# A change to a kernel

A Trainium2 kernel in raw Bass. Each change is traced through the code before it is run; then its result is given, and at the end why.

## The inputs

From the reference program:

~~~python
kernel_name = 'mk_gnn_resnorm_d4_gnn_r8_9eb4a3'
~~~

The reference program's inputs, by name, type and shape:

~~~text
x: float32 [6250, 64]
src: int32 [200000]
dst: int32 [200000]
edge_attr_64: float32 [200000, 64]
edge_weight: float32 [200000]
L0_gnn_W: float32 [4, 64, 64]
L0_gnn_b: float32 [64]
L1_gnn_u: float32 [32, 64]
L1_gnn_W1: float32 [256, 64]
L1_gnn_b1: float32 [64]
L1_gnn_W2: float32 [192, 64]
L1_gnn_b2: float32 [64]
L2_gnn_gamma: float32 [1]
L3_gnn_W: float32 [64, 64]
L3_gnn_b: float32 [64]
L3_gnn_gamma: float32 [64]
L3_gnn_beta: float32 [64]
L3_gnn_alpha: float32 [64]
~~~

## The kernel

This version passes the check below. Parts that the changes do not touch are left out, as marked.

~~~python
import concourse.bass as bass
from concourse import mybir
from contextlib import ExitStack
NODES, D, EDGES = 6250, 64, 200000
P = 128
CHUNKS = 8
SLAB = CHUNKS * P
HALF_SLAB = SLAB // 2
RING = 4
SLABS = -(-EDGES // (SLAB * RING)) * RING
TURNS = SLABS // RING
COLS = SLABS * CHUNKS
TURNED = -(-COLS // P)
NP = 6400
# ... lines 15 to 21 left out
GROUP = 5
KEYS = GROUP * HI
WCOLS = LO + 1
WIDE = P
GROUPS = NODES // GROUP
SPAN = 10
ROWS = GROUPS // SPAN
SETS = SPAN
QUAD = 2
BLOCKS = GROUPS // QUAD
BATCH = 5
UNIT = 2 * QUAD
UNITS = -(-GROUPS // UNIT)
# ... lines 35 to 37 left out
TABLE = BATCH + 1 + SPAN
HOTS = QUAD * 3 * LO
WEIGHTS = QUAD * 3 * WCOLS
def products_of(pairs):
    return pairs * HOTS + QUAD * (P - LO)
def planes_of(pairs):
    return products_of(pairs) + pairs * WEIGHTS
KCOLS = COLS + 2 * QUAD
PAIRS = UNITS * UNIT // QUAD
RECORD = 3
STREAM = 2
STREAMS = 25
WAYS = NODES // STREAMS
PARTS = (slice(0, HI // 2), slice(HI // 2, HI))
PER = WAYS // GROUP // QUAD
BATCHES = PER // BATCH
# ... lines 54 to 59 stand in the diff
HALF = 4 * PIECE
EIGHT = tuple((g * 8, min(NT, g * 8 + 8)) for g in range(-(-NT // 8)))
FOUR = tuple((q * 4, min(NT, q * 4 + 4)) for q in range(-(-NT // 4)))
FOUR_PAIRS = tuple((g * 4, min(NT // 2, g * 4 + 4)) for g in range(-(-NT // 8)))
MOST = P // 16 * 14
MASK = (1 << 22) - 1
EPS_LN, EPS_H = 1e-5, 1e-7
class Steps:
    def __init__(self):
        self.base = 0
    def stage(self, turns, *names):
        base, n = self.base, len(names)
        self.base += turns * n
# ... lines 73 to 78 left out
    def at(self, name):
        return self.nth[name]
# ... lines 81 to 87 left out
def gnn_kernel(nc, xT, src, dst, weight, eaT, consts, counts, small, mats, wide, gamma_h, out):
    BF16, F16 = mybir.dt.bfloat16, mybir.dt.float16
    F32, I32, I16 = mybir.dt.float32, mybir.dt.int32, mybir.dt.int16
# ... lines 91 to 94 left out
    ds = bass.ds
    ctx = ExitStack()
    with ctx:
        def sb(name, shape, dt=F32):
            return ctx.enter_context(nc.sbuf_tensor(name, shape, dt))
        def sem(name):
            return ctx.enter_context(nc.semaphore(name))
        X_full = sb("X", [P, NP])
        X = X_full[0:D, :]
        ACC_full = sb("ACC", [P, NP])
        ACC = ACC_full[0:D, :]
        T12 = sb("T12", [P, 2 * NP])
        T1_full = sb("T1", [P, NP])
        QW12 = T12[:, 0:WINDOWS * D].bitcast(BF16)
        QW3 = T1_full[:, 0:WINDOWS * D // 2].bitcast(BF16)
        NORM_full = sb("NORM", [P, NP])
        src_sb = sb("src_sb", [P, COLS], I32)
        rel = sb("rel", [P, COLS + 2 * CHUNKS])
        rel16 = sb("rel16", [P, COLS], I16)
        base_i = sb("base_i", [1, SLABS], I32)
        pos_i = sb("pos_i", [1, SLABS], I32)
        rounds_i = sb("rounds_i", [1, 1], I32)
        rounds_before = sb("rounds_before", [1, 1], I32)
        passes_before = sb("passes_before", [1, 1], I32)
        inexact_i = sb("inexact_i", [1, 1], I32)
# ... lines 120 to 123 left out
        idx = sb("idx", [P, RING, CHUNKS], I32)
# ... lines 125 to 133 left out
        def by_node(t, at, step=D):
# ... lines 135 to 137 left out
        XN, S2 = by_node(X_full, 0), by_node(X_full, NT * D)
# ... lines 139 to 141 left out
        HL, AGG, S1 = by_node(T1_full, NT * D), by_node(NORM_full, NT * D), by_node(T12, 6400)
        TT = T12[:, 0:2000].rearrange("p (k s n) -> p k s n", k=2, s=2)
        XT = T1_full[:, 0:NT // 2 * LO].rearrange("p (q n) -> p q n", n=LO)
        degrow = T12[0:1, 0:NODES]
        both = T12[0:LO, WINDOWS * D:WINDOWS * D + 2 * NT]
# ... lines 147 to 149 left out
        (n_sum, n_mean, n_var, n_std, n_s2, n_root, n_inv, n_time, n_mink, n_alpha, n_plus, n_arg, n_coef, n_back,
         n_u0, n_fac, n_clip, n_theta, n_exp, n_expm, n_sinhc, n_zc, n_poly, n_mask) = (T12[0:LO, 9600 + NT * i:9600 + NT * (i + 1)] for i in range(24))
        ONES, ONES3 = T1_full[:, NT * D:NT * D + P], T12[:, 10800:10800 + P]
        r_part, r_mean, r_sq, r_mu, r_neg, r_nmu, r_std, r_gain = (T1_full[0:LO, 3400 + D * i:3400 + D * (i + 1)] for i in range(8))
        s_space, s_mink, s_den, s_time, s_part, s_var, s_scale = (T1_full[0:LO, 4000 + i:4001 + i] for i in range(7))
        dst_i = WORK[:, 0:COLS].bitcast(I32)
# ... lines 156 to 160 left out
        bi = WORK[:, 5200:5200 + SLABS].bitcast(I32)
# ... lines 162 to 164 left out
        topi = WORK[:, 5602:5603].bitcast(I32)
        roundf = WORK[0:1, 5603:5604]
        lists = T12[:, 0:6 * KCOLS].rearrange("p (k c) -> p k c", k=6)
        key, key2, low, wa, wb, wc = (lists[:, k, 0:COLS] for k in range(6))
        starts, span_keys = (T12[:, a:a + 6 * SPAN].rearrange("p (u k) -> p u k", k=6) for a in (12464, 12528))
        sel_low, sel_col = T12[:, 12592:12602], T12[:, 12604:12614]
        quads = T12[:, 12616:12616 + QRING * 6 * QUAD // 2].bitcast(BF16).rearrange("p (s k t) -> p s k t", s=QRING, k=6)
        first_planes = T12[:, 9440:9440 + SLOTS * planes_of(UNIT // QUAD) // 2].bitcast(BF16).rearrange("p (s n) -> p s n", s=SLOTS)
        more_planes = X_full[:, 0:2 * SLOTS * planes_of(1) // 2].bitcast(BF16).rearrange("p (s n) -> p s n", s=2 * SLOTS)
        iota2 = X_full[:, 3072:3072 + P].bitcast(BF16).rearrange("p (n t) -> p n t", t=QUAD)
        firsts = NORM_full[:, 0:6 * PAIRS * QUAD // 2].bitcast(BF16).rearrange("p (w b k t) -> p w b k t", w=2, k=3, t=QUAD)
        firsts_at = firsts[:, :, 0:BLOCKS, :, :].rearrange("p w (a b) k t -> p b t w k a", b=BATCH)
        edge_rows = T1_full[:, 1000:1000 + TURNED * RECORD * P].rearrange("p (t e k) -> p t e k", t=TURNED, k=RECORD)
        ends = T12[:, 9440:9440 + 2 * 2 * RECORD * P].rearrange("p (s h e k) -> p s h e k", s=2, h=2, k=RECORD)
        got_rows = WORK[:, 0:SETS * RECORD * P].rearrange("p (q e k) -> p q e k", q=SETS, k=RECORD)
        met, met_too, met_last = WORK[:, 4800:4800 + 2 * P], WORK[:, 5056:5056 + 2 * P], WORK[:, 5312:5312 + P]
        back_no, one_no, group_row = WORK[:, 5440:5440 + P], WORK[:, 5830:5830 + P], WORK[:, 5960:5960 + LO]
        raw = WORK[:, 4000:4000 + 2 * 2 * LO].rearrange("p (s k n) -> p s k n", s=2, k=2)
        w_rest = WORK[:, 7968:7968 + LO]
        rg2 = T12[:, 11260:11300]
# ... lines 185 to 190 stand in the diff
        half_no = T12[:, 12170:12172]
# ... lines 192 to 198 stand in the diff
        kmax, kmin, mA, mB = (ACC_full[:, i * COLS:(i + 1) * COLS] for i in range(4))
        tri, one_sq, colno, farno = (T12[:, 11000:11128], T12[:, 11128:11256], NORM_full[:, 0:COLS], NORM_full[:, COLS:2 * COLS])
        rg = T12[:, 11300:11300 + 8 * SETS]
        g_lo, g_hi, g_n, g_off, g_group, g_first, g_last, g_small = (rg[:, i * SETS:(i + 1) * SETS] for i in range(8))
        lo_int, hi_int, start_int = (T12[:, a:a + SETS].bitcast(I32) for a in (11420, 11432, 11444))
        g_less, g_back = T12[:, 11456:11456 + SETS], T12[:, 11468:11468 + SETS]
        w_16 = WORK[:, 0:COLS // 2].bitcast(BF16)
        src_f = NORM_full[:, 2 * COLS:3 * COLS]
        src_t = NORM_full[:, 3 * COLS:4 * COLS].bitcast(I32)
        iota_f = WORK[:, 5700:5700 + WIDE]
        a_sb = T12[:, 0:STREAM * (WAYS * HI // 2)].bitcast(BF16).rearrange("p (s h d) -> p s h d", s=STREAM, h=HI)
        a_rows = T12[0:LO, 0:STREAM * (WAYS * HI // 2)].bitcast(BF16).rearrange("p (s n) -> p s n", s=STREAM)
        aw_sb = T12[:, 0:8 * HALF].rearrange("p (s n) -> p s n", s=8)
# ... lines 212 to 216 left out
        negj, e0c, one_c, eps_h = (sm[:, i:i + 1] for i in range(9, 13))
        mat = sb("mat", [P, 12 * D])
        W1d, W2c = (mat[0:D, i * D:(i + 1) * D] for i in (7, 10))
        W2b = mat[:, 9 * D:10 * D]
        W1c = sb("W1c", [P, P])
        W01, W23, WL3 = mat[:, 0:D], mat[:, 2 * D:3 * D], mat[:, 11 * D:12 * D]
        pqr = sb("pqr", [P, 3 * D])
        rowv = sb("rowv", [P, 7 * D])
        r_b0, r_c1, r_c2, r_b3, r_g3, r_be3, r_al3 = (rowv[0:LO, i * D:(i + 1) * D] for i in range(7))
        gam = sb("gam", [P, 1])
        banks = ctx.enter_context(nc.psum_tensor("banks", [P, 8, 512], F32))
        def slot_of(c):
            return c % (CHUNKS // 2) * 2 + c // (CHUNKS // 2)
# ... lines 230 to 236 stand in the diff
        qtable12 = nc.dram_tensor("qtable12", [NP, P], BF16).ap()
        qtable3 = nc.dram_tensor("qtable3", [NP, D], BF16).ap()
        rel_rows = nc.dram_tensor("rel_rows", [COLS + CHUNKS, P], I16).ap()
        loaded = sem("loaded")
        edges_step = sem("edges_step")
        vector_done, scalar_done, tensor_done = sem("vector_done"), sem("scalar_done"), sem("tensor_done")
        stage_done = sem("stage_done")
        round_set = sem("round_set")
        idx_ready = sem("idx_ready")
        slabs_begun = sem("slabs_begun")
        gathered = [sem(f"gathered{u}") for u in range(RING)]
        oh_ready = sem("oh_ready")
        windows_ready = sem("windows_ready")
# ... lines 250 to 264 left out
        tables_stored, tables_loaded = sem("tables_stored"), sem("tables_loaded")
# ... lines 266 to 282 left out
        block_loaded = [[sem(f"block_loaded{u}_{x}") for x in range(len(PARTS))] for u in range(STREAM)]
        block_used = sem("block_used")
        sums_taken = sem("sums_taken")
        rows_taken = sem("rows_taken")
        tile_used = sem("tile_used")
        sweep_copied = [sem(f"sweep_copied{e}") for e in range(2)]
        published, table_stored = sem("published"), sem("table_stored")
        p_stored = sem("p_stored")
        q_stored, q_loaded = sem("q_stored"), sem("q_loaded")
        at_setup = Steps().stage(1, "float", "pad", "negated", "slab_max", "all_max", "base_int", "base",
                                 "base_row", "base_float", "rel", "top", "all_top", "top_int", "round_count", "padded")
        at_range = Steps().stage(1, "src_f", "scaled", "whole", "hi_i", "hi", "low", "key", "far", "neg", "wa16", "rest_a", "wb16", "wc", "wb",
                                 "row_first", "group_first", "group_last", "farno", "starts0", "starts1", "colno", "iota2", "iota16", "back_no", "one_no", "group_row",
                                 "lanes", "lane", "half0", "half1", "sel_low", "sel_col", "positive",
# ... lines 297 to 303 stand in the diff
                     "mean space", "mean mink", "mean inverse", "mu", "one more", "den", "nmu", "product", "ip", "alpha", "plus", "square", "arg", "back", "coef", "far",
                     "u0", "u", "fac", "rest", "near", "away", "tangent", "u time", "norm2", "part norm", "var", "var inverse", "gain", "gained", "no time",
                     "mink u", "clip", "sinh", "theta inverse", "sinhc", "zc", "p0", "p1", "p2", "p3", "blend", "mask", "masked", "chosen", "out space", "cosh", "out")
        L2_SCALAR = ("moved1", "moved3", "moved5", "squared", "root", "abs", "nrm", "mean abs", "mean root", "arcroot", "ln", "squared u", "norm",
                     "squared v", "theta", "exp", "expm")
        v_order = Order(["sel", *[f"diag{k}" for k in range(7)], "u wide", "ones", "clipped", "plus", "roots",
                         "y0", "t0", "y1", "t1 scaled", "t1", "y2", "t2 scaled", "t2",
                         "ln0 xb", *[n for q in range(len(FOUR)) for n in [f"ln0 turned{q}"] + ([f"ln0 y{(q - 3) // 2}"] if q > 2 and q % 2 else [])],
                         *[f"ln0 y{g}" for g in range((len(FOUR) - 2) // 2, len(EIGHT))], *layer_norm_vector("ln0"),
                         *[f"{n}{q}" for q in range(NT // 2) for n in ("q", "r")], "q first", "q rest", "q second", "q third",
                         "ones nodes", "negone", "negtime", *[f"ln1 h{g}" for g in range(len(EIGHT))], "ln1 y", *layer_norm_vector("ln1"),
                         *[f"l2.{l} {n}" for l in range(2) for n in L2_VECTOR],
                         "ln2 y", *layer_norm_vector("ln2"), "y3", "ones again", "self", "agg self", "agg", "agg bias", "part3", "mu3", "sub3", "part sq3", "var3", "inverse3", "gain3",
# ... lines 317 to 326 left out
        def barrier(eng, n):
            eng.drain().then_inc(stage_done, 1)
            eng.wait_ge(stage_done, 5 * n)
        def of_nodes(a):
            return a.unsqueeze(2).to_broadcast([LO, NT, D])
        def of_features(r):
            return r.unsqueeze(1).to_broadcast([LO, NT, D])
        def tiles_of(bank, first, past):
            return banks[0:LO, bank, 0:(past - first) * D].rearrange("p (t f) -> p t f", f=D)
        def sides_of(g):
            n = min(NT // 2, 4 * g + 4) - 4 * g
            return banks[0:LO, g, 0:n * 2 * D].rearrange("p (t c f) -> p c t f", c=2, f=D)
        def load(eng, of, low, high):
            return nc.s_assert_within(eng.snap(eng.value_load(of) & MASK), low, high, skip_runtime_bounds_check_because="it was worked out within them")
        def loads(eng, of, low, high):
            _, values = nc.values_load_multi_w_load_instructions(of, engines=[eng.engine], min_val=low, max_val=high,
                                                                 skip_runtime_bounds_check_because="they were worked out within them")
# ... lines 344 to 351 stand in the diff
            return plane[:, h * HOTS + QUAD * 2 * LO:h * HOTS + QUAD * (2 * LO + P)].rearrange("p (n t) -> p t n", t=QUAD)
        def keys_view(plane, h):
            return plane[:, h * HOTS:h * HOTS + QUAD * 2 * P].rearrange("p (m j t) -> p t j m", j=2, t=QUAD)
        def before(eng, p, R):
            if PASSES[p] == "mlp":
                return load(eng, rounds_before[0:1, 0:1], 0, 3 * P), load(eng, passes_before[0:1, 0:1], 0, 3)
            return R * p, p
        def deg_nodes(i):
            return min(NODES, (i + 1) * DEG_GROUPS * GROUP) - i * DEG_GROUPS * GROUP
        def deg_cols(t, i):
            return t[:, i * DEG_GROUPS * GROUP:i * DEG_GROUPS * GROUP + deg_nodes(i)]
        def slab_no(RB, r, i, u):
            return (r + RB) * SLABS + i * RING + u
# ... lines 365 to 368 left out
        def inexact_of(eng):
            return load(eng, inexact_i[0:1, 0:1], 0, 1)
        block = ctx.enter_context(nc.Block())
        @block.sync
        def _(sp):
            for to, of in ((dst_i, dst), (src_sb[:], src), (w_in, weight), (cst[:], consts),
# ... lines 375 to 378 left out
                sp.dma_start(to, of).then_inc(loaded, 16)
# ... lines 380 to 383 left out
            def blocks_of_counts(k):
                def block_in(b, u):
                    for x, part in enumerate(PARTS):
                        sp.wait_ge(block_used, b * 2 + (k * STREAMS * 2 + x + 1))
                        sp.dma_start(a_sb[:, u, part, :], dense_c[ds(b * P, P), part.start * WAYS:part.stop * WAYS]
# ... lines 389 to 394 left out
            def rows_out(to, of, done):
                for first, past in ((0, MOST), (MOST, LO)):
                    sp.dma_start(to[0:NODES, :].rearrange("(t p) f -> p t f", p=LO)[first:past], of[first:past]).then_inc(done, 16)
            def plain_in(k):
                with sp.If(inexact > 0):
                    sp.wait_ge(vector_done, v_order.at(f"y{k}"))
                    rows_out(table, Y, table_stored)
                    sp.wait_ge(table_stored, 32 * (k + 1))
                with sp.Else():
                    blocks_of_counts(k)
            sp.wait_ge(rows_copied, TURNED)
            full = COLS // P
            sp.dma_start(rel_rows[0:full * P, :].rearrange("(t p) e -> p t e", p=P), turned[:, 0:full, :]).then_inc(rows_stored, 16)
            sp.dma_start(rel_rows[full * P:COLS, :], turned[0:COLS - full * P, full, :]).then_inc(rows_stored, 16)
            sp.dma_start(rel_rows[COLS:COLS + CHUNKS, :], turned[0:CHUNKS, 0, :]).then_inc(rows_stored, 16)
            sp.wait_ge(edges_copied, TURNED)
            sp.dma_start(edges_dram[0:full * P, :].rearrange("(t p) x -> p t x", p=P), edge_rows[:, 0:full, :, :].rearrange("p t e k -> p t (e k)")).then_inc(edges_stored, 16)
# ... lines 412 to 421 stand in the diff
            end()
            def batch_out(n, slot):
                sp.wait_ge(block_copied, n * BATCH + (BATCH + TURN))
                batch = dense_w[ds(n * (SPAN * KEYS), SPAN * KEYS), :].rearrange("(b k) l -> b k l", b=SPAN)
                for first, past in ((0, MOST), (MOST, LO)):
                    sp.dma_start(batch[:, 2 * first:2 * past, :].rearrange("b (m j) l -> m b (j l)", j=2),
                                 dense_out[first:past, slot, :, 1:1 + 2 * LO]).then_inc(batch_stored[slot], 16)
            def counts_block_out(b, slot):
                sp.wait_ge(block_copied, b * PER + (PER + TURN))
                sp.dma_start(dense_c[ds(b * P, P), :].rearrange("l (h d) -> l h d", d=WAYS), counts_out[slot]).then_inc(blocks_stored[slot], 16)
            sp.dma_start(dense_w[NODES * HI:(NODES + 3) * HI, :].rearrange("k l -> (k l)").rearrange("(p n) -> p n", p=LO), zeros[0:LO, 0:FILL]).then_inc(tails_stored, 16)
            tail = (NP - NODES) // 2
            sp.dma_start(qtable12[NODES:NP, :].rearrange("(p r) f -> p (r f)", r=2), zeros[0:tail, 0:P].bitcast(BF16)).then_inc(tails_stored, 16)
# ... lines 435 to 449 left out
            R = load(sp, rounds_i[0:1, 0:1], 1, P)
# ... lines 451 to 455 left out
            rows_out(table, PN, p_stored)
# ... lines 457 to 460 left out
            for to, of, n in ((QW12, qtable12, P), (QW3, qtable3, D)):
                row = of[0:P, :]
                windows = bass.AP(tensor=row.tensor, offset=row.offset, ap=[[n, P], [ALIGN * n, WINDOWS], [1, n]])
                sp.dma_start(to.rearrange("p (j f) -> p j f", f=n), windows).then_inc(q_loaded, 16)
            sp.wait_ge(p_stored, 32)
            end()
            def relT_in(row, u):
                sp.dma_start(relT[:, u % 2, :], rel_rows[ds(row * CHUNKS, CHUNKS), :].rearrange("(a c) e -> a (c e)", a=1).to_broadcast([P, SLAB]))\
                  .then_inc(relT_loaded[u % 2], 16)
            with sp.Fori(0, R) as r:
                with sp.Fori(0, TURNS) as i:
                    for u in range(RING):
                        sp.wait_ge(hotsT_ready, r * (SLABS + 1) + i * RING + (u + 1))
                        relT_in(i * RING + u, u)
                        for h in range(2):
                            sp.dma_start(ea_sb[h * D:(h + 1) * D, u % 2, :], eaT[ds(i * RING + u, 1), :, h * HALF_SLAB:(h + 1) * HALF_SLAB].rearrange("a f e -> f (a e)"))\
# ... lines 477 to 481 left out
            for l in range(2):
                def quarter_in(i, y, w):
# ... lines 484 to 486 left out
                    sp.dma_start(aw_sb[:, 4 * y + w, 0:past - first], rows_of[ds(i * (2 * LO) + y * LO, P), first:past]).then_inc(tile_loaded[4 * y + w], 16)
# ... lines 488 to 496 left out
            with sp.If(inexact > 0):
                sp.wait_ge(vector_done, v_order.at("y3"))
                rows_out(table, Y, table_stored)
                sp.wait_ge(table_stored, 32 * 4)
            with sp.Else():
# ... lines 502 to 506 left out
        @block.gpsimd
        def _(pool):
# ... lines 509 to 555 left out
            col = [pool.alloc_register(f"column{t}") for t in range(QUAD)]
            def take(s, b, deltas):
                slot = pool.snap(s & (QRING - 1), min_val=0, max_val=QRING - 1)
                at = []
                for t in range(QUAD):
                    pool.reg_alu(col[t], s + deltas[QUAD * b + t], COLS, ALU.min)
                    at.append(nc.s_assert_within(pool.snap(col[t]), 0, COLS, skip_runtime_bounds_check_because="a column is never before the first"))
                pool.wait_ge(more_products, s + 1)
                pool.sem_inc(quads_begun, 1)
                for t in range(QUAD):
                    last = nc.gpsimd.tensor_tensor(quads[:, ds(slot, 1), :, t].rearrange("p s k -> p (s k)"), lists[:, :, ds(at[t], 1)].rearrange("p k c -> p (k c)"),
                                                   starts[:, QUAD * b + t, :], ALU.subtract)
                last.then_inc(quad_taken, 1)
            with pool.Fori(0, ROWS) as i:
                row = loads(pool, rows_sb[0:1, ds(i * TABLE, TABLE)], -BLOCKS * COLS, BLOCKS * COLS)
                offs = [nc.s_assert_within(pool.snap(v & MASK), 0, BLOCKS * COLS, skip_runtime_bounds_check_because="they were worked out within them") for v in row[0:BATCH + 1]]
                pool.wait_ge(starts_set, i + 1)
                pool.sem_inc(spans_begun, 1)
                for b in range(BATCH):
                    with pool.If(offs[b + 1] > offs[b]):
                        with pool.Fori(offs[b], offs[b + 1]) as s:
                            take(s, b, row[BATCH + 1:])
                pool.wait_ge(quad_taken, offs[BATCH] + 1)
                nc.gpsimd.tensor_tensor(starts, starts, span_keys, ALU.add).then_inc(starts_set, 1)
            end()
            R = load(pool, rounds_i[0:1, 0:1], 1, P)
            def gathers(p):
                RB, _ = before(pool, p, R)
                with pool.Fori(0, R) as r:
                    with pool.Fori(0, TURNS) as i:
                        for u in range(RING):
                            pool.wait_ge(slabs_free, slab_no(RB, r, i, u) + 1)
                            nc.gpsimd.tensor_copy(idx[:, u, :], src_sb[:, ds((i * RING + u) * CHUNKS, CHUNKS)]).then_inc(idx_ready, 1)
                            pool.wait_ge(idx_ready, slab_no(RB, r, i, u) + 1)
                            pool.sem_inc(slabs_begun, 1)
                            for c in range(CHUNKS):
                                nc.gpsimd.indirect_dma_start(
                                    out=g_sb[:, u, c * D:(c + 1) * D], out_offset=None, in_=table,
                                    in_offset=bass.IndirectOffsetOnAxis(ap=idx[:, u, c:c + 1], axis=0)).then_inc(gathered[u], 16)
            def mlp_gathers():
                RB, _ = before(pool, 3, R)
                with pool.Fori(0, R) as r:
                    with pool.Fori(0, TURNS) as i:
                        for u in range(RING):
                            pool.wait_ge(idx_ready, slab_no(RB, r, i, u) + 1)
                            pool.sem_inc(slabs_begun, 1)
                            for c in range(CHUNKS):
                                nc.gpsimd.indirect_dma_start(
                                    out=g_sb[:, u, c * D:(c + 1) * D], out_offset=None, in_=table,
# ... lines 605 to 619 left out
        @block.vector
        def _(dve):
# ... lines 622 to 661 left out
            def ranges():
# ... lines 663 to 728 left out
                def columns_of(q):
# ... lines 730 to 744 left out
                    at(f"up{q}")
# ... lines 746 to 778 left out
                at("large")
                fin(V.scalar_tensor_tensor(g_hi, g_hi, -1.0, g_less, ALU.add, ALU.mult))
                at("more")
                fin(V.tensor_reduce(block_more, g_hi.rearrange("p (b t) -> p b t", t=QUAD), AX, ALU.max))
                fin(V.scalar_tensor_tensor(g_lo, g_small, float(FAR), g_lo, ALU.mult, ALU.add))
                at("block_more")
                fin(V.tensor_reduce(row_tot, block_more, AX, ALU.add))
                dve.wait_ge(rows_summed, 1)
                fin(V.tensor_copy(block_off[:, 0:1], banks[:, 0, 0:1]))
                for c in range(BATCH):
                    at(f"off{c}")
                    fin(V.tensor_tensor(block_off[:, c + 1:c + 2], block_off[:, c:c + 1], block_more[:, c:c + 1], ALU.add))
                at(f"off{BATCH}")
# ... lines 792 to 797 stand in the diff
                for q in range(SETS):
                    keys, w = raw[:, q % 2, 0, :], raw[:, q % 2, 1, :]
                    to = firsts_at[:, q // QUAD, q % QUAD, :, :, :]
                    step = lambda n: dve.wait_ge(firsts_step, q * 3 + n)
                    dve.wait_ge(firsts_copied, q + 1)
                    for j in range(2):
                        V.scalar_tensor_tensor(to[:, 0, j, :], keys, -float(KEYS * q + LO * j), group_row, ALU.add, ALU.subtract)
                    if q:
                        step(0)
                    V.tensor_tensor(w_rest, w, to[:, 1, 0, :], ALU.subtract).then_inc(firsts_step, 1)
                    step(1)
                    V.tensor_copy(to[:, 1, 1, :], w_rest).then_inc(firsts_step, 1)
                    step(2)
# ... lines 811 to 816 stand in the diff
                    V.memset(planes[:, :, pairs * HOTS:products_of(pairs)], 0.0)
                def one_hots(plane, pairs, keys):
                    return V.tensor_tensor(plane[:, 0:pairs * HOTS].rearrange("p (k n t) -> p k n t", n=LO, t=QUAD),
                                           iota2[:, 0:LO, :].unsqueeze(1).to_broadcast([P, 3 * pairs, LO, QUAD]),
                                           keys.unsqueeze(2).to_broadcast([P, 3 * pairs, LO, QUAD]), ALU.is_equal)
                def products(plane, pairs, h, weights):
                    first = products_of(pairs) + h * WEIGHTS
                    low = plane[:, h * HOTS + QUAD * 2 * LO:(h + 1) * HOTS].rearrange("p (n t) -> p n t", t=QUAD)
                    return V.tensor_tensor(plane[:, first:first + WEIGHTS].rearrange("p (k n t) -> p k n t", k=3, t=QUAD)[:, :, 0:LO, :],
                                           low.unsqueeze(1).to_broadcast([P, 3, LO, QUAD]),
                                           weights.unsqueeze(2).to_broadcast([P, 3, LO, QUAD]), ALU.mult)
                def quad_of(s):
                    return quads[:, ds(s & (QRING - 1), 1), :, :].rearrange("p s k t -> p (s k) t")
                def more_one_hots(s, x):
                    dve.wait_ge(quad_taken, s + 2)
                    dve.wait_ge(more_used, s + 1)
                    one_hots(more_planes[:, x, :], 1, quad_of(s)[:, 0:3, :]).then_inc(more_hots, 1)
                def more_weights(s, x):
                    dve.wait_ge(more_hots, s + 1)
                    products(more_planes[:, x, :], 1, 0, quad_of(s)[:, 3:6, :]).then_inc(more_products, 1)
                pairs = UNIT // QUAD
                def first_one_hots(u, v):
                    dve.wait_ge(first_used, u * pairs + pairs)
                    one_hots(first_planes[:, v, :], pairs, firsts[:, 0, ds(u * pairs, pairs), :, :].rearrange("p b k t -> p (b k) t")).then_inc(first_hots, 1)
                def first_weights(u, v):
                    dve.wait_ge(first_hots, u + 1)
                    for h in range(pairs):
                        products(first_planes[:, v, :], pairs, h, firsts[:, 1, ds(u * pairs + h, 1), :, :].rearrange("p b k t -> p (b k) t")).then_inc(first_products, 1)
                def mores(offs):
                    dve.wait_ge(more_used, offs[0] + SLOTS)
                    dve.sem_inc(mores_begun, 1)
# ... lines 848 to 871 stand in the diff
                V.memset(roff[:], 0.0).then_inc(round_set, 1)
                V.tensor_copy(pos_i[:], base_i[:]).then_inc(round_set, 1)
            def next_round():
                V.tensor_scalar(roff[:], roff[:], float(P), None, ALU.add).then_inc(round_set, 1)
                V.tensor_scalar(pos_i[:], pos_i[:], float(P), float(DUMP), ALU.add, ALU.min).then_inc(round_set, 1)
            def edge_pass(p, R):
                RB, PB = before(dve, p, R)
                begin_rounds()
                def one_hots(first, slot):
                    for c in range(CHUNKS):
                        last = V.tensor_scalar(oh[:, slot, c, :], iota, roff[:], rel[:, ds(first + c, 1)], ALU.add, ALU.is_equal)
                    last.then_inc(oh_ready, 1)
                with dve.Fori(0, R) as r:
                    dve.wait_ge(round_set, (RB + r) * 2 + (PB * 3 + 3))
                    one_hots(0, 0)
                    with dve.Fori(0, TURNS) as i:
                        for u in range(RING):
                            n = slab_no(RB, r, i, u)
                            pos = load(dve, pos_i[0:1, ds(i * RING + u, 1)], 0, DUMP)
# ... lines 891 to 893 left out
                            V.tensor_tensor(ACC[:, ds(pos, P)], ACC[:, ds(pos, P)], banks[0:D, u % 2, 0:P], ALU.add).then_inc(slabs_free, 1)
                    dve.wait_ge(oh_ready, one_hots_before(p, RB, R, r) + (SLABS + 1))
                    next_round()
            def mlp_pass(R):
                RB, PB = before(dve, 3, R)
# ... lines 899 to 902 left out
                with dve.Fori(0, R) as r:
                    def add_window(i, u, pos):
# ... lines 905 to 907 left out
                        V.tensor_tensor(ACC_full[:, ds(pos, P)], ACC_full[:, ds(pos, P)], banks[:, u % 2, 0:P], ALU.add).then_inc(slabs_free, 1)
# ... lines 909 to 912 left out
                    def turn(i, first, goes_on=True):
                        at = loads(dve, pos_i[0:1, 0:RING] if first == 0 else pos_i[0:1, ds(i * RING + (first - 1), RING + 1)], 0, DUMP)
                        for u in range(first, first + RING):
# ... lines 916 to 923 left out
                            V.tensor_tensor(hots[:, v, :, :, :],
                                            iota16[:, 1, :].rearrange("p (n t) -> p n t", t=2).unsqueeze(1).to_broadcast([P, CHUNKS // 2, P, 2]),
                                            rel16[:, ds((i * RING + u) * CHUNKS, CHUNKS)].rearrange("p (c t) -> p c t", t=2).unsqueeze(2).to_broadcast([P, CHUNKS // 2, P, 2]),
# ... lines 927 to 937 left out
                            if goes_on:
                                dve.wait_ge(parts_ready, m + 1)
                                V.tensor_copy(idx[:, w, :], src_sb[:, ds((i * RING + u + RING) * CHUNKS, CHUNKS)]).then_inc(idx_ready, 1)
# ... lines 941 to 947 left out
                    last, = loads(dve, pos_i[0:1, SLABS - 1:SLABS], 0, DUMP)
# ... lines 949 to 989 left out
            def plain_pass(k, no, R, acc):
# ... lines 991 to 997 left out
                with dve.Else():
# ... lines 999 to 1016 left out
            R = load(dve, rounds_i[0:1, 0:1], 1, P)
# ... lines 1018 to 1087 left out
            for l in range(2):
# ... lines 1089 to 1131 left out
                did_l("one more", V.tensor_scalar(s_time, r_mu[:, 0:1], 1.0, None, ALU.add))
                wl("one more")
# ... lines 1134 to 1245 left out
        @block.scalar
        def _(act):
# ... lines 1248 to 1264 left out
            for q in range(SETS):
# ... lines 1266 to 1270 left out
                to = firsts_at[:, q // QUAD, q % QUAD, :, :, :]
                C.activation(to[:, 0, 2, :], got[:, 1, :], ACT.Copy)
                C.activation(to[:, 1, 0, :], got[:, 2, :], ACT.Copy).then_inc(firsts_copied, 1)
            end()
            def batch(n, j, turn):
                nth, slot, b0 = j // BATCHES // 2, j // BATCHES % 2, j % 2
                for b in range(BATCH):
                    d = (j % BATCHES * BATCH + b) * QUAD * GROUP
# ... lines 1279 to 1282 left out
                    act.wait_ge(block_done, n * BATCH + (b + 1))
                    both = banks[0:LO, 2 * ((j * BATCH + b) % TURN):2 * ((j * BATCH + b) % TURN) + 2, :]
                    C.activation(dense_out[0:LO, b0, 2 * b:2 * b + 2, :], both[:, :, KEYS:KEYS + 2 * WCOLS], ACT.Copy)
                    C.activation(counts_out[slot][0:LO, :, d:d + QUAD * GROUP].rearrange("p h (g d) -> p h g d", g=QUAD), both[:, :, 0:KEYS].rearrange("p g (d h) -> p h g d", h=HI), ACT.Copy).then_inc(block_copied, 1)
                act.wait_ge(block_copied, n * BATCH + (BATCH + TURN))
                act.sem_inc(degs_begun, 1)
                C.activation(degp[0:LO, ds(n * SPAN, SPAN), :], dense_out[0:LO, b0, :, 0:2 * WCOLS:2 * WCOLS - 1], ACT.Copy).then_inc(degs_moved, 1)
# ... lines 1290 to 1296 left out
            R = load(act, rounds_i[0:1, 0:1], 1, P)
# ... lines 1298 to 1341 left out
            for l in range(2):
# ... lines 1343 to 1348 left out
                with act.Fori(0, NT // 2) as i:
                    for y in range(2):
                        act.wait_ge(tile_used, i * 8 + (4 * l * NT + 4 * y + 4))
                        C.activation(lt[:, y, :], (H if l else XN)[:, ds(i * 2 + y, 1), :], ACT.Copy).then_inc(rows_taken, 1)
# ... lines 1353 to 1399 left out
        @block.tensor
        def _(pe):
# ... lines 1402 to 1409 left out
            def edge_pass(p, R):
                RB, _ = before(pe, p, R)
# ... lines 1412 to 1422 left out
            def mlp_pass(R):
                pe.wait_ge(q_loaded, 32)
                RB, _ = before(pe, 3, R)
                def z_of(r, i, u, pos):
# ... lines 1427 to 1429 left out
                    for c in range(CHUNKS):
                        z, lhsT = z_sums[:, v, slot_of(c) * P:(slot_of(c) + 1) * P], hotsT[:, v, c * P:(c + 1) * P]
                        T.matmul(z, lhsT, QW12[:, ds(at * 2, P)], start=c in (0, 2), stop=False, skip_group_check=True)
                        T.matmul(z[:, 0:D], lhsT, QW3[:, ds(at, D)], start=False, stop=False, skip_group_check=True)
# ... lines 1434 to 1448 left out
                def turn(r, i, first):
                    at = loads(pe, pos_i[0:1, 0:RING] if first == 0 else pos_i[0:1, ds(i * RING + first, RING)], 0, DUMP)
# ... lines 1451 to 1480 left out
            def plain_pass(k, p, R):
# ... lines 1482 to 1488 left out
                with pe.Else():
                    counts_pass(k)
            def build_dense():
                def counts_of(plane, h, t, bank, begins):
                    T.matmul(banks[:, bank, 0:KEYS], lows_view(plane, h)[:, t, :], hots_view(plane, h)[:, t, :], start=begins, stop=False, skip_group_check=True)
                def weights_of(plane, pairs, h, t, bank):
                    for j in range(2):
                        for k in range(3):
                            first = products_of(pairs) + h * WEIGHTS + k * QUAD * WCOLS
                            to, past = KEYS + 1 + j * LO, first + QUAD * LO
                            low, high = (int(j == 0), int(j == 1)) if k == 2 else (0, 0)
                            last = T.matmul(banks[:, bank, to - low:to + LO + high], keys_view(plane, h)[:, t, j, :],
                                            plane[:, first - QUAD * low:past + QUAD * high].rearrange("p (n t) -> p t n", t=QUAD)[:, t, :],
# ... lines 1502 to 1512 left out
                def unit(u, v, blocks):
# ... lines 1514 to 1522 left out
                            last = weights_of(plane, UNIT // QUAD, h, t, UNIT * v + QUAD * h + t)
                        last.then_inc(first_used, 1)
                def close(bank):
                    T.matmul(banks[:, bank, 0:1], iota2[:, :, 0], none, start=False, stop=False, skip_group_check=True).then_inc(block_done, 1)
                def mores(v, offs):
                    with pe.If(offs[-1] > offs[0]):
                        for h, (begin, past) in enumerate(zip(offs, offs[1:])):
                            with pe.If(past > begin):
                                with pe.Fori(begin, past, 2) as s:
                                    more(s, 2 * h, UNIT * v + QUAD * h)
                                    with pe.If(past > s + 1):
                                        more(s + 1, 2 * h + 1, UNIT * v + QUAD * h)
                            close(UNIT * v + QUAD * h)
# ... lines 1536 to 1549 stand in the diff
                    for y in range(2):
                        pe.wait_ge(rows_taken, i * 2 + (l * NT + y + 1))
                        for h in range(2):
                            for c in range(2):
                                pe.wait_ge(tile_loaded[4 * y + 2 * h + c], i * 16 + (l * (NT // 2) + 1) * 16)
                            for j in range(4):
                                n = min(PIECE, SIDE - (4 * h + j) * PIECE)
                                last = [T.matmul(banks[c * D:(c + 1) * D, 4 * h + j, 0:n], lt[:, y, :], aw_sb[0:LO, 4 * y + 2 * h + c, j * PIECE:j * PIECE + n],
                                                 start=first and y == 0, stop=False, skip_group_check=True, tile_position=(0, c * D)) for c in range(2)]
                            for c in range(2):
                                last[c].then_inc(tile_used, 1)
                tiles(0, True)
                with pe.Fori(1, NT // 2) as i:
# ... lines 1563 to 1590 left out
            R = load(pe, rounds_i[0:1, 0:1], 1, P)
# ... lines 1592 to 1594 left out
            for i in range(DEG_STEPS):
# ... lines 1596 to 1598 left out
                to = banks[0:D, i % 4, 0:deg_nodes(i)].rearrange("p (g i) -> p i g", i=GROUP)
                v("sel")
                for n in range(GROUP):
                    for j in range(2):
                        last = T.matmul(to[:, n, :], sel[0:LO, n, j, :], degp[0:LO, i * DEG_GROUPS:i * DEG_GROUPS + groups, j],
# ... lines 1604 to 1606 left out
            for k in range(7):
                to = banks[:, 7, (k + 1) * D:(k + 2) * D]
                if k in (1, 2):
                    T.matmul(to, u_wide, (W1d, W2c)[k - 1], start=True, stop=False, skip_group_check=True)
                last = T.matmul(to, ones_wide, diags[:, k, :], start=k not in (1, 2), stop=True, skip_group_check=True)
# ... lines 1612 to 1637 left out
            def ln0_product(q):
# ... lines 1639 to 1643 left out
                for t in range(first, past):
                    to = banks[0:LO, 4 + g % 3, t % 8 * D:(t % 8 + 1) * D]
                    T.matmul(to, TT[:, 0, q % 2, (t - first) * LO:(t - first + 1) * LO], W01, start=True, stop=False, skip_group_check=True)
                    last = T.matmul(to, TT[:, 1, q % 2, (t - first) * LO:(t - first + 1) * LO], W23, start=False, stop=True, skip_group_check=True)
# ... lines 1648 to 1710 left out
def kernel(**inputs):
# ... lines 1712 to 1756 left out
    aps = {k: nc.dram_tensor("in_" + k, v.shape, mybir.dt.from_np(v.dtype), kind="ExternalInput").ap() for k, v in arrays.items()}
    out = nc.dram_tensor("out", (NODES, D), mybir.dt.float32, kind="ExternalOutput").ap()
# ... lines 1759 to 1761 left out
~~~

## The check

Each version is built for the chip and then run in the instruction-level simulator with its race detector on. The run must end, and the outputs must be finite and agree with the reference within bounds. A version can fail by a data race, a semaphore race, a deadlock, NaN or inf, wrong values, a read of memory that it has not written, or a refusal by the build. The simulator fills memory that was never written with NaN and refuses most reads of bytes that still belong to an earlier tile. The race detector takes semaphore waits and drains, with what follows from them, as order. Queue order serves between TensorE's matmuls and transposes, except in the row-tile case below; on another engine it does not order a compute instruction's write after an earlier compute instruction's read, whatever the distance. It also counts as data races, when nothing orders them, two engines on one PSUM bank and 32-partition quadrant, reads included; two matmuls from different row tiles of one tiling mode into one bank and quadrant; and two Pool instructions in which different Q7 cores both read or both write the same 16 partitions, the cores being counted from each operand's start partition. A wait on an engine's compute instruction covers its earlier compute instructions. Most reads of SBUF or PSUM bytes last written under another tensor's name are refused, padding included.

## Change 1, to the kernel above

~~~diff
--- before.py
+++ after.py
@@ -54,6 +54,7 @@
 DEG_GROUPS = 100
 DEG_STEPS = -(-GROUPS // DEG_GROUPS)
 FILL = 3 * HI
+WORD = 12
 EXACT = 256.0
 FAR = 4096
 SIDE, PIECE = NODES // 2, 391
@@ -185,6 +186,7 @@
         row_first, row_tot, row_off, g_all = (rg2[:, i:i + 1] for i in range(4))
         block_more, block_off = rg2[:, 4:9], rg2[:, 10:16]
         table_int = T12[:, 11400:11400 + TABLE].bitcast(I32)
+        steps_int = T12[:, 11480:11480 + BATCH].bitcast(I32)
         sel = T12[:, 11520:11520 + GROUP * 2 * D].rearrange("p (i j f) -> p i j f", i=GROUP, j=2)
         lanes = T12[:, 12200:12200 + P]
         turned = T1_full[:, 0:TURNED * P // 2].bitcast(I16).rearrange("p (t e) -> p t e", e=P)
@@ -192,7 +194,8 @@
         counts_out = [t[:, 0:HI * WAYS // 2].bitcast(BF16).rearrange("p (h d) -> p h d", h=HI) for t in (T1_full, ACC_full)]
         dense_out = WORK[:, 0:2 * SPAN * 2 * WCOLS].rearrange("p (s b n) -> p s b n", s=2, b=SPAN)
         rows_sb = X_full[0:1, 3500:3500 + P * TABLE].bitcast(I32)
-        offs_sb = X_full[0:1, 5600:5600 + P * BATCH].bitcast(I32)
+        steps_sb = X_full[0:1, 5600:5600 + P * BATCH].bitcast(I32)
+        words_sb = X_full[0:1, 3200:3200 + UNITS + 1].bitcast(I32)
         degp = NORM_full[:, NP - 2 * GROUPS:NP].rearrange("p (g j) -> p g j", j=2)
         zeros = WORK[:, 7900:7900 + FILL]
         none = WORK[:, 7900:7901].bitcast(BF16)[:, 0:1]
@@ -230,7 +233,7 @@
         z_sums = banks[:, 2:6, :].rearrange("p (s b) n -> p s (b n)", s=2)
         table = nc.dram_tensor("table", [NODES, D], F32).ap()
         rows_dram = nc.dram_tensor("rows", [P, TABLE], I32).ap()
-        offs_dram = nc.dram_tensor("offs", [P, BATCH], I32).ap()
+        steps_dram = nc.dram_tensor("steps", [P, BATCH], I32).ap()
         edges_dram = nc.dram_tensor("edges", [COLS, P * RECORD], F32).ap()
         dense_w = nc.dram_tensor("dense_w", [(NODES + 3) * HI, LO], F32).ap()
         dense_c = nc.dram_tensor("dense_c", [STREAMS * P, HI * WAYS], BF16).ap()
@@ -297,7 +300,7 @@
                                  *[n for q in range(SETS + 1) for n in ([f"{n}{q}" for n in ("below", "meets", "hi", "lo", "back", "from", "lo_int", "up", "hi_int")] if q < SETS else [])
                                    + ([f"{n}{q - 1}" for n in ("past", "members", "first", "last")] if q else [])],
                                  "offset", "columns", "span", "count", "small", "kept", "start", "start_int", "large", "more", "block_more", "base", "row_tot",
-                                 "off0", *[f"off{c}" for c in range(1, BATCH + 1)], "delta", "offs_int", "table")
+                                 "off0", *[f"off{c}" for c in range(1, BATCH + 1)], "delta", "offs_int", "table", "high steps")
         at_flag = Steps().stage(1, "most", "all_most", "many", "thrice", "passes", "inexact_int", "passes_int", "rounds")
         at_split = Steps().stage(4, *[f"{n}{x}" for x in range(len(PARTS)) for n in ("first", "rest", "second", "third")])
         L2_VECTOR = ("moved0", "moved2", "moved4", "moved6", "space", "inverse", "quotient", "twice", "time", "time2", "mink", "scale", "scaled", "part", "mean", "mean2",
@@ -344,8 +347,17 @@
             if low < 0:
                 return values
             return [nc.s_assert_within(eng.snap(v & MASK), low, high, skip_runtime_bounds_check_because="they were worked out within them") for v in values]
-        def offs_of(eng, block, n):
-            return loads(eng, offs_sb[0:1, ds(block, n)], 0, BLOCKS * COLS)
+        def bounded(eng, value):
+            return nc.s_assert_within(eng.snap(value & MASK), 0, BLOCKS * COLS, skip_runtime_bounds_check_because="steps are counted up to the last one")
+        def offs_of(eng, steps, unit, n):
+            _, words = nc.values_load_multi_w_load_instructions(words_sb[0:1, ds(unit, n)], engines=[eng.engine], min_val=0, max_val=COLS << WORD | COLS,
+                                                                skip_runtime_bounds_check_because="they were worked out within them")
+            offs = [bounded(eng, eng.snap(steps))]
+            for word in words:
+                offs.append(bounded(eng, offs[-1] + (word & (1 << WORD) - 1)))
+                offs.append(bounded(eng, offs[-1] + (word >> WORD)))
+            eng.reg_mov(steps, offs[-1])
+            return offs
         def hots_view(plane, h):
             return plane[:, h * HOTS:h * HOTS + QUAD * 2 * LO].rearrange("p (n t) -> p t n", t=QUAD)
         def lows_view(plane, h):
@@ -412,10 +424,10 @@
             sp.dma_start(edges_dram[full * P:COLS, :], edge_rows[0:COLS - full * P, full, :, :].rearrange("p e k -> p (e k)")).then_inc(edges_stored, 16)
             sp.wait_ge(range_step, at_range(0, "table"))
             sp.dma_start(rows_dram, table_int).then_inc(tables_stored, 16)
-            sp.dma_start(offs_dram, table_int[:, 0:BATCH]).then_inc(tables_stored, 16)
+            sp.dma_start(steps_dram, steps_int).then_inc(tables_stored, 16)
             sp.wait_ge(tables_stored, 32)
             sp.dma_start(rows_sb, rows_dram.rearrange("(a p) k -> a (p k)", a=1)).then_inc(tables_loaded, 16)
-            sp.dma_start(offs_sb, offs_dram.rearrange("(a p) k -> a (p k)", a=1)).then_inc(tables_loaded, 16)
+            sp.dma_start(steps_sb, steps_dram.rearrange("(a p) k -> a (p k)", a=1)).then_inc(tables_loaded, 16)
             sp.wait_ge(tables_loaded, 32)
             sp.wait_ge(edges_stored, 32)
             sp.wait_ge(rows_stored, 48)
@@ -792,6 +804,7 @@
                 fin(V.tensor_tensor(g_lo.rearrange("p (b t) -> p b t", t=QUAD), g_lo.rearrange("p (b t) -> p b t", t=QUAD),
                                     block_off[:, 0:BATCH].unsqueeze(2).to_broadcast([P, BATCH, QUAD]), ALU.subtract))
                 fin(V.tensor_copy(table_int[:, 0:BATCH + 1], block_off))
+                V.tensor_copy(steps_int, block_more)
                 at("delta")
                 fin(V.tensor_scalar(table_int[:, BATCH + 1:TABLE], g_lo, 1.0, None, ALU.add))
                 V.memset(firsts[:, :, BLOCKS:PAIRS, :, :], -1.0)
@@ -811,6 +824,10 @@
                     V.tensor_tensor(to[:, 1, 2, :], w_rest, to[:, 1, 1, :], ALU.subtract).then_inc(firsts_step, 1)
                 dve.wait_ge(firsts_step, 3 * SETS)
                 V.memset(zeros, 0.0)
+                dve.wait_ge(tables_loaded, 32)
+                fin(V.tensor_scalar(words_sb, steps_sb[:, 1:2 * (UNITS + 1):2], WORD, None, ALU.logical_shift_left))
+                at("high steps")
+                V.tensor_tensor(words_sb, words_sb, steps_sb[:, 0:2 * (UNITS + 1):2], ALU.bitwise_or)
             def build_dense():
                 for pairs, planes in ((UNIT // QUAD, first_planes), (1, more_planes)):
                     V.memset(planes[:, :, products_of(pairs):planes_of(pairs)].rearrange("p s (k n) -> p s k n", n=QUAD * WCOLS)[:, :, :, QUAD * LO:QUAD * WCOLS], 1.0)
@@ -848,24 +865,23 @@
                     for h, (begin, past) in enumerate(zip(offs, offs[1:])):
                         with dve.If(past > begin):
                             with dve.Fori(begin, past, 2) as s:
+                                more_one_hots(s, 2 * h)
+                                more_weights(s, 2 * h)
                                 with dve.If(past > s + 1):
-                                    for j in range(2):
-                                        more_one_hots(s + j, 2 * h + j)
-                                    for j in range(2):
-                                        more_weights(s + j, 2 * h + j)
-                                with dve.Else():
-                                    more_one_hots(s, 2 * h)
-                                    more_weights(s, 2 * h)
+                                    more_one_hots(s + 1, 2 * h + 1)
+                                    more_weights(s + 1, 2 * h + 1)
+                steps = dve.alloc_register("steps")
+                dve.reg_mov(steps, 0)
                 with dve.Fori(0, UNITS // 2) as i:
                     for v in range(2):
                         first_one_hots(i * 2 + v, v)
                         first_weights(i * 2 + v, v)
                         if v == 0:
-                            offs = offs_of(dve, i * 4, 5)
+                            offs = offs_of(dve, steps, i * 2, 2)
                         mores(offs[2 * v:2 * v + 3])
                 first_one_hots(dve.snap(UNITS - 1, min_val=0, max_val=UNITS - 1), 0)
                 first_weights(dve.snap(UNITS - 1, min_val=0, max_val=UNITS - 1), 0)
-                mores(offs_of(dve, BLOCKS - 1, 2))
+                mores(offs_of(dve, steps, UNITS - 1, 1)[0:2])
                 end()
             def begin_rounds():
                 V.memset(ACC_full[:], 0.0).then_inc(round_set, 1)
@@ -1536,14 +1552,16 @@
                     with pe.Else():
                         for h in range(len(offs) - 1):
                             close(UNIT * v + QUAD * h)
+                steps = pe.alloc_register("steps")
+                pe.reg_mov(steps, 0)
                 with pe.Fori(0, UNITS // 2) as i:
                     for v in range(2):
                         unit(i * 2 + v, v, 2)
                         if v == 0:
-                            offs = offs_of(pe, i * 4, 5)
+                            offs = offs_of(pe, steps, i * 2, 2)
                         mores(v, offs[2 * v:2 * v + 3])
                 unit(UNITS - 1, 0, 1)
-                mores(0, offs_of(pe, BLOCKS - 1, 2))
+                mores(0, offs_of(pe, steps, UNITS - 1, 1)[0:2])
                 end()
             def dense_pass(l):
                 def tiles(i, first):
~~~

### Trace

1. The diff, hunk by hunk.
- `WORD = 12` is added.
- `steps_int` is added at T12 columns 11480 to 11484, int32.
- `offs_sb` becomes `steps_sb`, X_full row 0 from 5600. `words_sb` is new, X_full row 0 from 3200, `UNITS + 1` words.
- `offs_dram` becomes `steps_dram`, still [P, BATCH].
- `at_range` gains a last name, "high steps".
- `offs_of` now loads packed words and keeps a running register `steps`. `bounded` is new.
- The sync queue stores `steps_int` and loads `steps_sb`, with `tables_stored` and `tables_loaded` unchanged in count.
- Vector copies `block_more` to `steps_int`, later waits `tables_loaded` 32, shifts and ORs into `words_sb`.
- In the vector `mores`, the two branches are merged, and the register is used.
- The tensor engine gets the same register form.

2. Constants. GROUPS = 6250/5 = 1250. BLOCKS = 625. UNIT = 4, so UNITS = ceil(1250/4) = 313. TABLE = 5 + 1 + 10 = 16. SLABS = ceil(200000/4096)*4 = 196, so COLS = 1568, below 4096. Two counts of 12 bits fit a word, and `COLS << WORD | COLS` is about 6.4 million, exact in int32.

3. `steps_int`, T12 11480:11485. Printed neighbours are `g_back` 11468:11478 and `sel` from 11520, so no printed overlap. Is it written before the DMA reads it? Its copy carries no increment, but the next `fin` (the "table" write) follows it on the same engine, and sync waits `at_range(0, "table")`. A wait on a later vector instruction covers the earlier one. `block_more` itself was waited by `at("block_more")`. This closes.

4. Step names. After `at(f"off{BATCH}")` the fins are delta (g_lo), offs_int (table copy) and table. The unfinned copy adds no count. The next fin is the shift, named "high steps", which `at("high steps")` awaits. Between them only `firsts_step` is incremented in the printed lines. The count agrees, and the in-place OR reads a shift result that has landed.

5. Shift and OR operands. `steps_sb[:, 1:628:2]` gives 314 elements, `steps_sb[:, 0:628:2]` also 314, and `words_sb` has 314. `steps_sb` has 640 words, so the slice is inside. The Trainium skill's raw-bit mode says logical shifts and bitwise operations are exact on the 32-bit lane. Element k holds block 2k low and block 2k+1 high, since row p, entry b is block 5p+b. The layout is right.

6. Does the vector wait on `tables_loaded` close a cycle? Sync needs `range_step` at "table", issued before vector reaches the wait, and its own two stores. The printed lines between show no dependence back. The full 32 means both loads landed, so both DMA writes precede the vector writes. No race here.

7. `offs_of` arithmetic. First trip: steps 0, words 0 and 1, offs = [0, s0, s0+s1, s0+s1+s2, s0+s1+s2+s3]. The slices `[0:3]` and `[2:5]` match blocks 0,1 and 2,3. Trip 155: i*2 = 310, words 310 and 311, blocks 620 to 623. Last: word 312, `[0:2]` gives block 624 only. The register carries on across trips on each engine. The values match the old offsets.

8. Vector `mores` order. Old: hots s, hots s+1, weights s, weights s+1. New: hots s, weights s, hots s+1, weights s+1. Each `more_one_hots` waits `quad_taken` s+2 and `more_used` s+1; each `more_weights` waits `more_hots` s+1. Does hots of s+1 depend on something that needs the old order? `more_used` s+2 concerns an earlier slot's use. Pool's take(s) waits on `more_products`, which the weights now raise sooner. Nothing tightens.

9. Placement of `words_sb` in X_full. `iota2` takes 3072:3200, so the start 3200 is free. The end is 3200 + 314 = 3514. But `rows_sb = X_full[0:1, 3500:3500 + P * TABLE]` starts at 3500. Are columns 3500 to 3513 really shared? Both are views of X_full, partition 0, 4-byte words. Yes: `words_sb` elements 300 to 313 are `rows_sb` elements 0 to 13, that is the first table row (16 words) but for its last two.

10. Which write is last? Sync's DMA fills `rows_sb`, counted in `tables_loaded`; vector waits for 32 and then writes the shift and OR. So on every schedule the packed words replace row 0. No printed line reloads `rows_sb`. The order is waited, so this is no race, and the bytes are initialised under the same tensor name.

11. Who reads row 0? Pool: `row = loads(pool, rows_sb[0:1, ds(i * TABLE, TABLE)], ...)` at i = 0, after the range stage's `end()`. `offs` becomes words 300 to 305, blocks 600 to 611, instead of 0 and the first sums. The deltas become words 306 to 313 plus two true ones.

12. How large are these words? 200000 edges over 1250 groups is about 160 per group, and a column holds 128 edges. With an even spread of edges a typical group would need a second column, so a block would likely have at least one further step, perhaps 1 to 3. A word is about 1 + 4096 = 4097 up to about 12291. True offsets over all 625 blocks total perhaps one to two thousand.

13. Pool at i = 0. If some `offs[b+1] > offs[b]`, it enters `take(s, ...)` with s at 4097 or more and waits `more_products` s + 1. Vector has produced no further quads yet and cannot, since its `more_one_hots(0, ...)` waits `quad_taken` >= 2, beyond what pool will raise. If no pair rises, pool goes to `pool.wait_ge(quad_taken, offs[BATCH] + 1)`, a value of 4098 or more, with nothing taken. Either way pool stops.

14. Vector then stops at its first nonempty block with its correct offset 0, waiting for `quad_taken` from pool. The tensor engine waits for products, scalar for `block_done`. All wait for ever. Could the words be zero so that nothing changes? Only if blocks 600 to 611 had no further step, against 160 edges per group with an even spread.

15. Bounds. The masked values stay below 980000, and the column is clamped by `ALU.min` with COLS, so no access goes out of range before the stop.

16. Weighing. Packing, register sums and step counts hold. The overlap of `words_sb` with 14 words of `rows_sb` is certain on every schedule and is met on the pool's first row. The forecast is a hang in the dense build; wrong values would need the waits to be met, which they cannot be.

Verdict before the run: it deadlocks (chance of passing: 3 in 100).

### Result

The version deadlocked.

~~~text
DeadlockException: Deadlock detected!
simulate(): machine quiescent with 11 timeline(s) still parked — deadlock:
  Core 0: DVE waits for PL, PL waits for DVE.
  The program has branches, so an instruction said to be still to come may never run.
  Core 0: DVE is stuck at I-2853 (RegisterAlu, just before kernel.py:836): quad_taken (Sem155) is 1 and must be >= 2. PL I-1153 (TensorTensor, kernel.py:578) would add 1, but comes 7 instructions after I-1137, where PL is stuck; 4 more instructions would add to it.
  Core 0: PL is stuck at I-1137 (EventSemaphore): more_products (Sem163) is 8 and must be >= 86. DVE I-2867 (TensorTensor, kernel.py:842) would add 1, but comes 5 instructions after I-2853, where DVE is stuck; 9 more instructions would add to it.
  Core 0: SP is stuck at I-12056 (FusedRegOps, just before kernel.py:439): block_copied (Sem167) is 4 and must be >= 9. ACT I-6463 (Activation, kernel.py:1302) would add 1, but comes 1 instruction after I-6462, where ACT is stuck; 124 more instructions would add to it.
  Core 0: PE is stuck at I-8073 (Matmult, kernel.py:1509): more_hots (Sem162) is 0 and mus
~~~

## Trying a fix

Step 9 found it: `words_sb` runs over `rows_sb`. PL, parked on `more_products` at 8 of 86, has finished no `take`; DVE waits for `quad_taken` 2 and has 1. The 86, below step 13's 4098, likely comes from row 1 after zero words. The message is cut after PE.

~~~diff
--- before.py
+++ after.py
@@ -194,5 +194,5 @@
         counts_out = [t[:, 0:HI * WAYS // 2].bitcast(BF16).rearrange("p (h d) -> p h d", h=HI) for t in (T1_full, ACC_full)]
         dense_out = WORK[:, 0:2 * SPAN * 2 * WCOLS].rearrange("p (s b n) -> p s b n", s=2, b=SPAN)
-        rows_sb = X_full[0:1, 3500:3500 + P * TABLE].bitcast(I32)
+        rows_sb = X_full[0:1, 3514:3514 + P * TABLE].bitcast(I32)
         steps_sb = X_full[0:1, 5600:5600 + P * BATCH].bitcast(I32)
         words_sb = X_full[0:1, 3200:3200 + UNITS + 1].bitcast(I32)
~~~

`words_sb` ends at 3514, where `rows_sb` now begins; its 2048 words end at 5562, before `steps_sb` at 5600. Pool then reads its true first row, and the offsets agree on all engines. No count or wait moves. The risk is a left-out view on columns 5548 to 5561, or a fault in the packed words or the merged order that the deadlock hid. Neither shows in the printed lines, so a pass is likely. Chance of passing: 85 in 100.

The patched version passed the check.

The run confirms that the deadlock is gone and the outputs agree; the patched version was not run on a chip. The patch cures the fault: the bytes are disjoint, with no wait added and nothing given up. That no view live at the same time lies on columns 5548 to 5561 was a guess, which the pass supports. The zero words and row 1 stay likely, since no run read them. No other printed place needs mending.

## Why change 1 failed

The code decides the case: two live views of the same bytes, with a waited overwrite. The waits make it no race, so Pool gets loop bounds that differ from those of Vector and Tensor. By the code a chip would overwrite the same offsets and hang too (not run). Before the change no printed line wrote over `rows_sb` between its load and its reads: there was no `words_sb`.

The trace in hindsight. The forecast of a hang was right. Steps 9 to 11 decided it and hold. Step 12, "about 1 + 4096 = 4097 up to about 12291", is a guess from an even spread of edges. Step 13, "s at 4097 or more", is false: Pool's wait for 86 gives s = 85. Its "a value of 4098 or more" rests on the same guess and would fail if word 305 were zero. Step 14, "Could the words be zero so that nothing changes?", is mistaken: zeros would also erase any true steps of row 0, which Vector still expects. Step 14's "The tensor engine waits for products" is false too: the message has PE waiting for `more_hots`. The result settles that Pool stopped at its first `take`, at s = 85; it does not show the packed words. Step 3's "so no printed overlap" is false: `aw_sb` covers T12 columns 0 to 12511. That overlap is harmless, since sync fills `aw_sb` only in the later dense pass, after `steps_int` has been stored. Steps 3, 4, 6 and 11 rested partly on left-out lines, and the run reached the dense build past those waits.

To carry over. When a change adds a hand-placed view into a shared tensor, compute its first and last columns from the real constants and compare them with those of every view that is live at the same time; a waited overwrite is no race, but it can feed one engine different loop bounds from its partners.
